# A change to a kernel

A Trainium2 kernel in raw Bass. Each change is traced through the code before it is run; then its result is given, and at the end why.

## The inputs

From the reference program:

~~~python
kernel_name = 'mk_seq_postln_d2_jaxref_r8_9a7290'
~~~

The reference program's inputs, by name, type and shape:

~~~text
L0_attn_hidden_states: float32 [8, 512, 128]
L0_attn_Wq: float32 [128, 1024]
L0_attn_Wk: float32 [128, 1024]
L0_attn_Wv: float32 [128, 1024]
L0_attn_Wo: float32 [1024, 128]
L0_attn_rel_bias_table: float32 [32, 16]
L0_ffn_gate_W: float32 [128, 8]
L0_ffn_gate_b: float32 [8]
L0_ffn_W1: float32 [8, 128, 256]
L0_ffn_b1: float32 [8, 256]
L0_ffn_W2: float32 [8, 256, 128]
L0_ffn_b2: float32 [8, 128]
L0_ffn_ln_gamma: float32 [128]
L0_ffn_ln_beta: float32 [128]
L1_attn_qkv_w: float32 [128, 384]
L1_attn_qkv_b: float32 [384]
L1_attn_qn_scale: float32 [8]
L1_attn_qn_bias: float32 [8]
L1_attn_kn_scale: float32 [8]
L1_attn_kn_bias: float32 [8]
L1_attn_ttt_gate: float32 [128, 512]
L1_attn_ttt_val: float32 [128, 512]
L1_attn_ttt_proj: float32 [512, 128]
L1_attn_proj_w: float32 [128, 128]
L1_attn_proj_b: float32 [128]
L1_ffn_norm_weight: float32 [128]
L1_ffn_router_weight: float32 [16, 128]
L1_ffn_router_bias: float32 [16]
L1_ffn_fc1_weight: float32 [16, 512, 128]
L1_ffn_fc1_bias: float32 [16, 512]
L1_ffn_fc2_weight: float32 [16, 128, 512]
L1_ffn_fc2_bias: float32 [16, 128]
~~~

## The kernel

This version passes the check below. Parts that the changes do not touch are left out, as marked.

~~~python
from contextlib import ExitStack
import math
import numpy as np
import concourse.bass as bass
from concourse import mybir
from concourse.alu_op_type import AluOpType as ALU
F32 = mybir.dt.float32
F32R = mybir.dt.float32r
FP16 = mybir.dt.float16
BF16 = mybir.dt.bfloat16
I32 = mybir.dt.int32
U32 = mybir.dt.uint32
ACT = mybir.ActivationFunctionType
AX = mybir.AxisListType
P = 128
D = 128
# ... lines 17 to 54 left out
def attention(core, ins, keep):
    nc = core.nc
    x, ident, wo, bias = (keep[k] for k in ("x", "ident", "wo", "bias"))
# ... lines 58 to 68 left out
    with ExitStack() as st:
# ... lines 70 to 83 left out
        bank = lambda name: core.ps(st, name, [P, SEQ])
# ... lines 85 to 140 left out
        def _(pe):
# ... lines 142 to 188 left out
            def scores(p, i):
                if is_pair(p):
                    if i == 0:
                        if p == 0:
                            keep_busy(pe, turn_ps[1], ident, 10)
# ... lines 194 to 264 left out
            keep_busy(pe, turn_ps[1], ident, 8)
# ... lines 266 to 270 left out
            keep_busy(pe, turn_ps[1], ident, 12)
# ... lines 272 to 446 left out
    def __init__(self, core, st, scales=1, ends=None):
# ... lines 448 to 500 left out
def keep_busy(pe, bank, ident, n):
    for _ in range(n):
        pe.transpose(bank[:, 0:P], ident[:, :], ident[:, :])
# ... lines 504 to 509 left out
    hot, top, gb, w1, b1_rows, ident = (keep[k] for k in ("hot", "top", "gb", "w1", "b1_rows", "ident"))
# ... lines 511 to 564 left out
        ones, before = core.sb(st, "ones", [P, P]), core.sb(st, "before", [P, P])
# ... lines 566 to 643 left out
            then(dve.tensor_tensor_scan(flat(run[:, :, :]), flat(carry_t[:, :, :]), flat(total[:, :, :]), 0.0, ALU.mult, ALU.add))
            then(dve.tensor_scalar(groups_i[:, :, :], apart(run)[:, :, :, TILES - 1], float(P - 1), None, ALU.add))
            then(dve.tensor_single_scalar(groups_i[:, :, :], groups_i[:, :, :], 7, ALU.arith_shift_right))
            then(dve.tensor_copy(groups[:, :, :], groups_i[:, :, :]))
            then(dve.tensor_tensor_scan(flat(upto[:, :, :]), flat(carry_e[:, :, :]), flat(groups[:, :, :]), 0.0, ALU.mult, ALU.add))
            then(dve.tensor_tensor(base[:, :, :], upto[:, :, :], groups[:, :, :], ALU.subtract))
            then(dve.tensor_tensor(slot[:, :, :], run[:, :, :], total[:, :, :], ALU.subtract))
            then(dve.scalar_tensor_tensor(slot[:, :, :], flat(base[:, :, :]).unsqueeze(2).to_broadcast([P, R * E_0, TILES]), float(P),
                                          slot[:, :, :], ALU.mult, ALU.add))
            then(dve.tensor_tensor(apart(slot), apart(slot), by_expert(before_ps), ALU.add))
            then(dve.tensor_tensor(apart(slot), apart(slot), by_expert(hot), ALU.mult))
            then(dve.tensor_reduce(place[:, :, :], slot[:, :, :].rearrange("p (i e) t -> p i t e", i=R), AX.X, ALU.add))
            then(dve.tensor_copy(place_i[:, :, :], place[:, :, :]))
            then(dve.tensor_single_scalar(digit_i[:, 0, :, :], place_i[:, :, :], P - 1, ALU.bitwise_and))
            then(dve.tensor_copy(low[:, :, :], digit_i[:, 0, :, :]))
            dve.tensor_scalar(minus_low[:, :], low[:, 1, :], -1.0, None, ALU.mult).then_inc(low_ready, 1)
            then(dve.tensor_single_scalar(digit_i[:, 1, :, :], place_i[:, :, :], 7, ALU.arith_shift_right))
            then(dve.tensor_copy(high[:, :, :], digit_i[:, 1, :, :]))
            over = lambda v: v.unsqueeze(2).to_broadcast([P, TILES, K])
            for i in range(R):
                then(dve.tensor_tensor(in_tile[i][:, :, :], over(high[:, i, :]), tile_no[:, :].unsqueeze(1).to_broadcast([P, TILES, K]), ALU.is_equal))
                if i == 0:
                    dve.tensor_tensor(what[0][:, :, 0, :], in_tile[0][:, :, :], over(token_tile[:, :]), ALU.mult).then_inc(what_ready, 1)
                    dve.tensor_scalar(what[0][:, :, 1, :], in_tile[0][:, :, :], token_line[:, 0:1], None, ALU.mult).then_inc(what_ready, 1)
                    dve.tensor_tensor(in_lane[0][:, :, :], low[:, 0, :].unsqueeze(2).to_broadcast([P, TILES, P]),
                                      lane[:, :].unsqueeze(1).to_broadcast([P, TILES, P]), ALU.is_equal).then_inc(in_lane_ready, 1)
                else:
                    dve.tensor_tensor(what[1][:, :, 0, :], in_tile[1][:, :, :], over(high[:, 0, :]), ALU.mult).then_inc(what_ready, 1)
                    dve.tensor_tensor(what[1][:, :, 1, :], in_tile[1][:, :, :], over(low[:, 0, :]), ALU.mult).then_inc(what_ready, 1)
            for i in range(R):
                then(dve.tensor_tensor(owned[:, i, :, :], upto[:, i, :].unsqueeze(1).to_broadcast([P, K, E_0]),
                                       tile_no[:, :].unsqueeze(2).to_broadcast([P, K, E_0]), ALU.is_le))
            then(dve.tensor_reduce(owner[:, :, :], owned[:, :, :, :], AX.X, ALU.add))
            then(dve.tensor_scalar(expert[:, :, :], owner[:, :, :], float(E_0 - 1), None, ALU.min))
            then(dve.tensor_copy(home[:, :], place[:, 1, :]))
            for i in range(R):
                dve.wait_ge(looked_up, i + 1)
                then(dve.tensor_copy(line[i][:, :], back_ps[i][:, 1, :]))
                then(dve.scalar_tensor_tensor(source[:, i, :], back_ps[i][:, 0, :], float(P), line[i][:, :], ALU.mult, ALU.add))
def experts_0(core, keep, i):
    nc = core.nc
    w1, w2, b2, ident = (keep[k] for k in ("w1", "w2", "b2", "ident"))
    source, expert = keep["source"], keep["expert"]
    table, result = (keep["x_rows"], keep["mid_rows"]) if i == 0 else (keep["mid_rows"], keep["last_rows"])
    IN_W, OUT_W = table.shape[1], result.shape[1]
    X_AT, WEIGHT_AT, SUM_AT = (0, D, D) if i == 0 else (D, 2 * D, 0)
    F, ROW_RING, X_RING, W_RING = H_0 // P, 4, 8, 3
    with ExitStack() as st:
        ring = lambda name, shape, k, dt=F32: [core.sb(st, f"{name}{j}", shape, dt) for j in range(k)]
        xg, row = ring("xg", [P, IN_W], X_RING), ring("row", [P, OUT_W], ROW_RING)
        own, xgT, hT, y = ring("own", [P, W1_W], W_RING), ring("xgT", [P, P], 2), ring("hT", [P, F, P], 2), ring("y", [P, D], 2)
        bank = lambda name: [core.ps(st, f"{name}{j}", [P, 512]) for j in range(2)]
        x_ps, y_ps = bank("x_ps"), bank("y_ps")
        h_ps = [[core.ps(st, f"h_ps{j}_{f}", [P, 512]) for f in range(F)] for j in range(2)]
        names = ("x_turned", "x_ready", "own_ready", "h_done", "hT_by_act", "hT_by_dve", "y_done", "y_ready", "row_ready")
        (x_turned, x_ready, own_ready, h_done, hT_by_act, hT_by_dve, y_done, y_ready, row_ready) = (core.sem(n) for n in names)
        gathered, sent = [core.sem(f"gathered{j}") for j in range(X_RING)], [core.sem(f"sent{j}") for j in range(ROW_RING)]
        block = st.enter_context(nc.Block())
        live = lambda m: 0 <= m < SLOT_TILES
        STEPS = SLOT_TILES + 2
        def experts_of(eng, m):
            _, four = nc.values_load_multi_w_load_instructions(
                expert[0:1, i, m:m + 4], engines=[eng.engine], min_val=0, max_val=E_0 - 1,
                skip_runtime_bounds_check_because="places_0 writes the smaller of a count and E_0 - 1")
            return four
        @block.gpsimd
        def _(pool):
            if i == 0:
                pool.wait_ge(keep["x_out"], 64)
            for n in range(SLOT_TILES):
                r = n % X_RING
                if n >= X_RING:
                    pool.wait_ge(row_ready, n - X_RING + 1)
                pool.indirect_dma_start(out=xg[r][:, :], out_offset=None, in_=table,
                                        in_offset=bass.IndirectOffsetOnAxis(ap=source[:, i, n:n + 1], axis=0)).then_inc(gathered[r], 16)
        @block.tensor
        def _(pe):
            def turn_rows(n):
                pe.wait_ge(gathered[n % X_RING], 16 * (n // X_RING + 1))
                if n >= 2:
# ... lines 724 to 748 stand in the diff
                if live(n - 1):
                    first_layer(n - 1)
                if live(n - 2):
                    if (n - 2) % 4 == 0:
                        four = experts_of(pe, n - 2)
                    second_layer(n - 2, four[(n - 2) % 4])
        @block.scalar
        def _(act):
            four = None
            def copy_own(n):
                nonlocal four
                if n % 4 == 0:
                    four = experts_of(act, n)
                if n >= W_RING:
                    act.wait_ge(hT_by_act, n - W_RING + 1)
                    act.wait_ge(hT_by_dve, n - W_RING + 1)
                act.copy(own[n % W_RING][:, :], flat(w1[:, bass.ds(four[n % 4], 1), :])).then_inc(own_ready, 1)
            def hidden(m):
                act.wait_ge(h_done, m + 1)
                if m >= 2:
                    act.wait_ge(y_done, m - 1)
                act.activation(hT[m % 2][:, 0, :], h_ps[m % 2][0][:, 0:P], ACT.Relu,
                               bias=own[m % W_RING][:, H_0:H_0 + 1]).then_inc(hT_by_act, 1)
            if i == 0:
                act.wait_ge(keep["w_in"], 80)
            copy_own(0)
            copy_own(1)
            for n in range(STEPS):
                if live(n):
                    act.wait_ge(x_turned, n + 1)
                    if n >= 2:
                        act.wait_ge(h_done, n - 1)
                    act.copy(xgT[n % 2][:, :], x_ps[n % 2][:, 0:P]).then_inc(x_ready, 1)
                if live(n - 1):
                    hidden(n - 1)
                if live(n + 2):
                    copy_own(n + 2)
        @block.vector
        def _(dve):
            def hidden(m):
                dve.wait_ge(h_done, m + 1)
                if m >= 2:
                    dve.wait_ge(y_done, m - 1)
                dve.tensor_scalar(hT[m % 2][:, 1, :], h_ps[m % 2][1][:, 0:P], own[m % W_RING][:, H_0 + 1:H_0 + 2], 0.0,
                                  ALU.add, ALU.max).then_inc(hT_by_dve, 1)
            def add_row(m, e):
                rows, r = xg[m % X_RING], m % ROW_RING
                x_row, weight = rows[:, X_AT:X_AT + D], rows[:, WEIGHT_AT:WEIGHT_AT + 1]
                dve.wait_ge(y_done, m + 1)
                dve.tensor_tensor(y[m % 2][:, :], y_ps[m % 2][:, 0:D], flat(b2[:, bass.ds(e, 1), :]), ALU.add).then_inc(y_ready, 1)
                dve.wait_ge(y_ready, m + 1)
                if m >= ROW_RING:
                    dve.wait_ge(sent[r], 16 * (m // ROW_RING))
                if i == 0:
                    dve.scalar_tensor_tensor(row[r][:, 0:D], y[m % 2][:, :], 0.5, x_row, ALU.mult, ALU.add)
                    dve.tensor_copy(row[r][:, 2 * D:], rows[:, WEIGHT_AT + 1:])
                dve.scalar_tensor_tensor(row[r][:, SUM_AT:SUM_AT + D], y[m % 2][:, :], weight, x_row, ALU.mult, ALU.add).then_inc(row_ready, 1)
            if i == 0:
                dve.wait_ge(keep["w_in"], 80)
            for n in range(1, STEPS):
                if live(n - 1):
                    hidden(n - 1)
                if live(n - 2):
                    if (n - 2) % 4 == 0:
                        four = experts_of(dve, n - 2)
                    add_row(n - 2, four[(n - 2) % 4])
        @block.sync
        def _(sp):
            for m in range(SLOT_TILES):
                r = m % ROW_RING
                sp.wait_ge(row_ready, m + 1)
                sp.dma_start(result.rearrange("(j p) w -> p j w", p=P)[:, m, :], row[r][:, :]).then_inc(sent[r], 16)
            for r in range(ROW_RING):
                sp.wait_ge(sent[r], 16 * (SLOT_TILES // ROW_RING))
TTT_HEADS, HD = 16, 8
HID = 512
HC = HID // P
def home_ttt(core, st, keep):
    keep["gate"], keep["val"], keep["projT"] = (core.sb(st, n, [P, HID]) for n in ("gate", "valw", "projT"))
    keep["proj"] = core.sb(st, "proj", [P, HC, D])
    keep["v"] = core.sb(st, "v", [P, TILES, D])
    keep["ones"], keep["shift_columns"] = core.sb(st, "ones", [P, P]), core.sb(st, "shift_columns", [P, 2])
    keep["shift"] = core.sb(st, "shift", [P, 2 * D])
    keep["k_parts"] = keep["q_parts"] = [core.sb(st, f"turned_{half}", [P, N_TOK], F32R) for half in ("hi", "lo")]
def finish_and_project(core, ins, keep, gamma, beta):
    nc = core.nc
    x, ident, qk, v, ones, turned = (keep[k] for k in ("x", "ident", "qk", "v", "ones", "k_parts"))
    ALL_W, ALL_B, V_AT, HEADS_2 = 5 * D, 8 * D, 4 * D, 2 * TTT_HEADS
    with ExitStack() as st:
# ... lines 838 to 848 left out
        bank = lambda name: core.ps(st, name, [P, 512])
        x_ps, k_ps, qk_ps, v_ps = bank("x_ps"), bank("k_ps"), [bank(f"qk_ps{i}") for i in range(4)], [bank(f"v_ps{i}") for i in range(2)]
# ... lines 851 to 896 left out
        def _(pe):
            def turn_x(c):
# ... lines 899 to 901 left out
                for j in range(4):
                    mm = pe.transpose(x_ps[:, j * P:(j + 1) * P], x[:, 4 * c + j, :], ident[:, :])
# ... lines 904 to 933 left out
            for i in range(2):
                mm = pe.transpose(x_ps[:, i * P:(i + 1) * P], shift[:, i * D:(i + 1) * D], ident[:, :])
# ... lines 936 to 941 left out
            keep_busy(pe, qk_ps[3], ident, 30)
# ... lines 943 to 954 left out
        def _(act):
# ... lines 956 to 963 left out
            def copy_x(c):
# ... lines 965 to 968 left out
                act.copy(xT[c % 2][:, :], x_ps[:, :]).then_inc(xT_ready, 1)
# ... lines 970 to 994 left out
            for i in range(2):
                act.copy(columns_of[:, i:i + 1], x_ps[:, i * P:i * P + 1]).then_inc(columns_ready, 1)
# ... lines 997 to 1128 left out
def enter_ffn_0(core, ins, keep, gamma, beta):
    nc = core.nc
    x, xT, ident = keep["x"], keep["xT"], keep["ident"]
    w1, w2, b2, gw, gb, g_in, w_in, x_out = (keep[k] for k in ("w1", "w2", "b2", "gw", "gb", "g_in", "w_in", "x_out"))
    LAST = Norms.GROUPS - 1
    with ExitStack() as st:
        norms = Norms(core, st)
        BANKS = 6
        bank = [core.ps(st, f"tt{i}", [P, 4, P]) for i in range(BANKS)]
# ... lines 1138 to 1202 left out
        def _(pe):
# ... lines 1204 to 1214 left out
            def logits(c):
                pe.wait_ge(*copied(c))
                for k in range(4 * c, 4 * c + 4):
                    pe.matmul(keep["logit_ps"][:, k, :], xT[:, k * P:(k + 1) * P], gw[:, :], start=True, stop=True)
                    keep_busy(pe, idle_ps, ident, 1)
            keep_busy(pe, idle_ps, ident, 32)
            for c in range(4):
                turn(c)
                keep_busy(pe, idle_ps, ident, 5)
# ... lines 1224 to 1258 left out
    qk, v, kT, ident = (keep[k] for k in ("qk", "v", "k_parts", "ident"))
# ... lines 1260 to 1422 left out
def newton_schulz(core, keep, grad_ps):
    nc = core.nc
    ident, ones = keep["ident"], keep["ones"]
# ... lines 1426 to 1429 left out
    with ExitStack() as st:
# ... lines 1431 to 1440 left out
        x_ps = [flat(g[:, :, :]) if len(g.shape) == 3 else g[:, :] for g in grad_ps]
        s_ps = [x[:, 0:P] for x in x_ps]
        names = ("copied", "squared", "totals", "rooted", "eps_done", "inv_ready", "turned", "const_ready", "updated",
                 "a_done", "a_ready", "t_ready", "aa_done", "b_ready", "ba_done", "ba_ready",
                 "a2_done", "a2_ready", "t2_ready", "aa2_done", "b2_ready", "g_done", "g_ready",
                 "x_done", "xT_done", "x_ready", "xT_ready")
        (copied, squared, totals, rooted, eps_done, inv_ready, turned, const_ready, updated,
         a_done, a_ready, t_ready, aa_done, b_ready, ba_done, ba_ready,
         a2_done, a2_ready, t2_ready, aa2_done, b2_ready, g_done, g_ready,
         x_done, xT_done, x_ready, xT_ready) = (core.sem(n) for n in names)
# ... lines 1451 to 1456 left out
        def _(act):
            for m in range(M):
                act.activation(first[m], x_ps[m], ACT.Copy, scale=grad_scale).then_inc(copied, 1)
# ... lines 1460 to 1466 left out
            for r in range(PAIRS):
# ... lines 1468 to 1470 left out
                for m in range(M):
                    act.wait_ge(x_done, nth(r, m))
                    act.copy(Xs[r + 1][m][:, :], x_ps[m]).then_inc(x_ready, 1)
        @block.vector
        def _(dve):
# ... lines 1476 to 1520 left out
            for m, w in enumerate((gate, val, projT)):
                dve.wait_ge(x_done, nth(PAIRS, m))
                dve.scalar_tensor_tensor(w[:, :], x_ps[m], -LR, w[:, :], ALU.mult, ALU.add).then_inc(updated, 1)
# ... lines 1524 to 1527 left out
        def _(pe):
# ... lines 1529 to 1542 left out
            for r in range(PAIRS + 1):
                for m in range(M):
                    pe.wait_ge(xT_ready, nth(r, m))
                    if r:
                        pe.wait_ge(x_ready, nth(r - 1, m))
# ... lines 1548 to 1564 left out
                for m in range(M):
# ... lines 1566 to 1570 left out
                    pe.matmul(x_ps[m], left[:, :], Xs[r][m][:, :], start=True, stop=True).then_inc(x_done, 1)
# ... lines 1572 to 1578 left out
CAP = N_TOK // E_1
HALVES = CAP // P
# ... lines 1581 to 1585 left out
    x, qT, wpT, xT, rows, by_expert, ident = (keep[k] for k in ("x", "q_parts", "projT", "xT", "rows", "by_expert", "ident"))
# ... lines 1587 to 1614 left out
        through = lambda n: n < CHUNKS
# ... lines 1616 to 1897 left out
    by_expert, slots, ident = keep["by_expert"], keep["slots"], keep["ident"]
# ... lines 1899 to 1905 left out
        diff, same, before = i32("diff", [P, P]), core.sb(st, "same", [P, P]), core.sb(st, "before", [P, P])
# ... lines 1907 to 2117 left out
def experts_1(core, ins, keep, out):
    nc = core.nc
    x = keep["x"]
    slots, ident, b1_all, b2_all = (keep[k] for k in ("slots", "ident", "b1_all", "b2_all"))
# ... lines 2122 to 2124 left out
    with ExitStack() as st:
# ... lines 2126 to 2130 left out
        h_ps = [core.ps(st, f"eh_ps{i}", [P, 2, CAP]) for i in range(2)]
        x_ps = [core.ps(st, f"x_ps{i}", [P, CAP]) for i in range(2)]
        y_ps = [core.ps(st, f"y_ps{i}", [P, HALVES, D]) for i in range(2)]
        names = ("w_turned", "w1_ready", "w2_ready", "gate_ready", "x_turned", "x_ready", "h_done", "h_ready",
                 "y_done", "y_biased", "y_ready", "scattered")
        (w_turned, w1_ready, w2_ready, gate_ready, x_turned, x_ready, h_done, h_ready,
         y_done, y_biased, y_ready, scattered) = (core.sem(n) for n in names)
# ... lines 2138 to 2169 left out
        def _(pool):
# ... lines 2171 to 2178 left out
            def scatter(m):
# ... lines 2180 to 2183 left out
                pool.wait_ge(y_ready, m + 1)
# ... lines 2185 to 2201 left out
        def _(pe):
# ... lines 2203 to 2215 left out
            def turn_rows(n):
                pe.wait_ge(gathered[n % X_RING], 16 * HALVES * visit(n, X_RING))
                if n >= 2:
                    pe.wait_ge(x_ready, n - 1)
                for a in range(HALVES):
                    mm = pe.transpose(x_ps[n % 2][:, a * P:(a + 1) * P], xe[n % X_RING][:, a, 0:D], ident[:, :])
                mm.then_inc(x_turned, 1)
            def first_layer(n):
                pe.wait_ge(x_ready, n + 1)
                pe.wait_ge(w1_ready, n + 1)
                for c in range(FC):
                    if c % 2 == 0 and n >= 1:
                        pe.wait_ge(h_ready, 2 * n - 1 + c // 2)
                    mm = pe.matmul(h_ps[c // 2][:, c % 2, :], w1T[n % 2][:, c, :], xeT[n % 2][:, :], start=True, stop=True)
                    if c % 2:
                        mm.then_inc(h_done, 1)
            def second_layer(m):
# ... lines 2233 to 2236 left out
                for a in range(HALVES):
                    for c in range(FC):
                        mm = pe.matmul(y_ps[m % 2][:, a, :], hT[m % 2][:, c, a * P:(a + 1) * P], w2T[m % 3][:, c, :], start=(c == 0), stop=(c == FC - 1))
# ... lines 2240 to 2249 left out
        def _(act):
# ... lines 2251 to 2257 left out
            for n in range(E_1):
                if n >= 2:
                    act.wait_ge(y_done, n - 1)
                for c in range(FC):
                    act.wait_ge(h_done, 2 * n + c // 2 + 1)
                    g = act.activation(hT[n % 2][:, c, :], h_ps[c // 2][:, c % 2, :], ACT.Gelu, bias=b1_all[:, FC * n + c:FC * n + c + 1])
# ... lines 2264 to 2279 left out
        def _(dve):
# ... lines 2281 to 2285 left out
            def copy_rows(n):
# ... lines 2287 to 2289 left out
                dve.tensor_copy(xeT[n % 2][:, :], x_ps[n % 2][:, :]).then_inc(x_ready, 1)
                dve.wait_ge(gathered[n % X_RING], 16 * HALVES * visit(n, X_RING))
                dve.tensor_copy(gate[n % X_RING][:, :], xe[n % X_RING][:, :, D + n:D + n + 1].rearrange("p a b -> p (a b)")).then_inc(gate_ready, 1)
            def finish(m):
# ... lines 2294 to 2298 left out
                dve.tensor_tensor(y[r][:, :, :], y_ps[m % 2][:, :, :], b2_all[:, m * D:(m + 1) * D].unsqueeze(1).to_broadcast([P, HALVES, D]),
                                  ALU.add).then_inc(y_biased, 1)
                dve.wait_ge(y_biased, m + 1)
                dve.tensor_tensor(y[r][:, :, :], y[r][:, :, :], gate[m % X_RING][:, :].unsqueeze(2).to_broadcast([P, HALVES, D]), ALU.mult).then_inc(y_ready, 1)
# ... lines 2303 to 2345 left out
    core = Core(nc)
# ... lines 2347 to 2349 left out
            "ident": core.sb(st, "ident", [P, P]),
# ... lines 2351 to 2382 left out
~~~

## The check

Each version is built for the chip and then run in the instruction-level simulator with its race detector on. The run must end, and the outputs must be finite and agree with the reference within bounds. A version can fail by a data race, a semaphore race, a deadlock, NaN or inf, wrong values, a read of memory that it has not written, or a refusal by the build. The simulator fills memory that was never written with NaN and refuses most reads of bytes that still belong to an earlier tile.

## Change 1, to the kernel above

~~~diff
--- before.py
+++ after.py
@@ -724,25 +724,28 @@
                     pe.wait_ge(x_ready, n - 1)
                 pe.transpose(x_ps[n % 2][:, 0:P], xg[n % X_RING][:, 0:D], ident[:, :]).then_inc(x_turned, 1)
             def first_layer(m):
-                pe.wait_ge(own_ready, m + 1)
-                pe.wait_ge(x_ready, m + 1)
                 if m >= 2:
                     pe.wait_ge(hT_by_act, m - 1)
                     pe.wait_ge(hT_by_dve, m - 1)
+                keep_busy(pe, h_ps[m % 2][0], ident, 2)
+                pe.wait_ge(own_ready, m + 1)
+                pe.wait_ge(x_ready, m + 1)
                 for f in range(F):
                     mm = pe.matmul(h_ps[m % 2][f][:, 0:P], own[m % W_RING][:, f * P:(f + 1) * P], xgT[m % 2][:, :], start=True, stop=True)
                 mm.then_inc(h_done, 1)
             def second_layer(m, e):
+                if m >= 2:
+                    pe.wait_ge(y_ready, m - 1)
+                keep_busy(pe, y_ps[m % 2], ident, 2)
                 pe.wait_ge(hT_by_act, m + 1)
                 pe.wait_ge(hT_by_dve, m + 1)
-                if m >= 2:
-                    pe.wait_ge(y_ready, m - 1)
                 for f in range(F):
                     mm = pe.matmul(y_ps[m % 2][:, 0:D], hT[m % 2][:, f, :], w2[:, bass.ds(F * e + f, 1), :].rearrange("p a d -> p (a d)"),
                                    start=(f == 0), stop=(f == F - 1))
                 mm.then_inc(y_done, 1)
             if i == 0:
                 pe.wait_ge(keep["w_in"], 80)
+            keep_busy(pe, y_ps[0], ident, 24)
             for n in range(STEPS):
                 if live(n):
                     turn_rows(n)
~~~

### Trace

1. Hunks in order.
 - `first_layer(m)`: the `hT_by_act`/`hT_by_dve` waits (m >= 2) move above the `own_ready` and `x_ready` waits. `keep_busy(pe, h_ps[m % 2][0], ident, 2)` is inserted between them.
 - `second_layer(m, e)`: the `y_ready` wait moves to the front, followed by `keep_busy(pe, y_ps[m % 2], ident, 2)`, then the `hT_by_act`/`hT_by_dve` waits.
 - Block prologue: `keep_busy(pe, y_ps[0], ident, 24)` after the conditional `w_in` wait.

2. Names and operands. `keep_busy` is a module function issuing `pe.transpose(bank[:, 0:P], ident[:, :], ident[:, :])`. `ident` is unpacked at the top of `experts_0`, and its allocation prints as `core.sb(st, "ident", [P, P])`. The destinations come from `core.ps(..., [P, 512])`; columns 0:128 in fp32 are 512 bytes of one 2 KiB bank. `turn_rows` already performs a transpose of this form with `ident`, so reading SBUF and writing PSUM is legal here. No allocation is added: x_ps 2 + y_ps 2 + h_ps 4 = 8 banks.

3. Does filler overwrite a hidden result still being read? Bank `h_ps[m % 2][0]` is read only by ACT in `hidden(m)`, which increments `hT_by_act` on completion.
 - m=0, 1: no earlier reader in the block.
 - m=2: the filler hits `h_ps[0][0]` after `hT_by_act >= 1`, so `hidden(0)` has finished reading.
 - m=5: bank `h_ps[1][0]`, wait 4, so `hidden(3)` is complete.
 - m=SLOT_TILES-1: wait SLOT_TILES-2, the count reached by `hidden(SLOT_TILES-3)`, same parity.
 The moved wait stands before the filler, so it guards the new write. DVE reads `h_ps[..][1]`, a different bank.

4. Does the filler reach a y bank too early? The reader is DVE's `tensor_tensor(y[m % 2]..., y_ps[m % 2]...)` with `.then_inc(y_ready, 1)`. At m=2, `y_ready >= 1` means `add_row(0)` has read `y_ps[0]`. At m=3, 2 covers `y_ps[1]`; at m=7, 6 covers `add_row(5)`. The `pe.wait_ge(y_ready, m - 1)` line now precedes the filler, which settles it.

5. Could a filler land between a real matmul and its reader? On PE, trip n runs `turn_rows(n)`, `first_layer(n-1)`, `second_layer(n-2)`. At n=3 the order is x_ps[1], filler h_ps[0][0], the h_ps[0] matmuls, filler y_ps[1], the y_ps[1] matmuls. Meanwhile DVE may read `y_ps[0]` from m=0, and ACT may read `h_ps[1][0]` from m=1: other banks. The next filler on `y_ps[0]` is m=2, behind `y_ready >= 1`. No filler separates f=0 from f=1 of one accumulation.

6. Do the transposes corrupt the sum? Identity values sit in the bank when `start=(f == 0)` arrives; `first_mm` clears the bits and overwrites, then f=1 adds. The Trainium skill's PSUM page says matmuls complete in program order, so filler writes land before the real ones. Each h matmul has `start=True`. The value is unchanged.

7. Prologue, i=0: 24 transposes to `y_ps[0]`, then 2 more at `second_layer(0)`; its first reader waits for `y_done >= 1`, which only the real matmul raises. The filler carries no increment, so every semaphore count stays as it was.

8. Prologue, i=1: no PE wait precedes it. Could DVE of the i=0 block still be reading that physical bank? The previous block is closed with its ExitStack before the second call. The code depends on that boundary in printed lines: for i=1, `copy_own(0)` writes `own[0]` with no wait, although i=0's PE and DVE read such buffers to the end, and SP closes the block by waiting on every `sent[r]`, which serves the next block's gathers only if the boundary joins engines. That bank handover is therefore ordered by the block end. `ident` is constant by then.

9. Can reordering waits deadlock? Within `first_layer` PE issues no increment between the moved waits, so the set required before the matmul is the same four. At m=2, `hT_by_act >= 1` needs h_done 1, already issued. In `second_layer(2)`, `y_ready >= 1` needs y_done 1 from trip n=2. No wait depends on the later waits of its own call.

10. Dependents of PE increments: ACT's `xgT` overwrite waits on `h_done >= n - 1`, and hT overwrite on `y_done >= m - 1`; both come from real matmuls after their reads of xgT and hT. `experts_of(pe, ...)` stays before `second_layer`, untouched.

11. Weighing: no fault is found. The riskiest new access is the unguarded i=1 prologue write to `y_ps[0]`, resting on the block boundary; next is the filler into `y_ps[m % 2]`, closed by the raised `y_ready` wait. The version is expected to pass.

Verdict before the run: it passes the check (chance of passing: 95 in 100).

### Result

The version passed the check. It also gave the right result on a Trainium2 chip.

## Why change 1 passed

A near version failed with a data race:

~~~text
PsumBankConflict: PSUM bank conflict (core 0): Activation READ(x_ps1_244) and the earlier PE WRITE(x_ps1_244) both use PSUM bank 1, partitions 0-31, and nothing orders them: the earlier instruction is PE instruction #6195 and engine Activation is only synchronized with PE instructions through #6193.
Prior Instruction I-15634 :  PE Matmult out=[dt.float32@x_ps1_244_set+128:[[512, 128], [1, 128]]] in=[dt.float32@ident_2_set:[[128, 128], [1, 128]], dt.float32@ident_2_set:[[128, 128], [1, 128]]] start_tensor_calc=True stop_tensor_calc=True is_transpose=True tile_size=(128, 128) tile_position=(0, 0) 
[cut]
~~~

From that version to this one:

~~~diff
--- before.py
+++ after.py
@@ -725,17 +725,19 @@
                 pe.transpose(x_ps[n % 2][:, 0:P], xg[n % X_RING][:, 0:D], ident[:, :]).then_inc(x_turned, 1)
             def first_layer(m):
-                pe.wait_ge(own_ready, m + 1)
-                pe.wait_ge(x_ready, m + 1)
                 if m >= 2:
                     pe.wait_ge(hT_by_act, m - 1)
                     pe.wait_ge(hT_by_dve, m - 1)
+                keep_busy(pe, h_ps[m % 2][0], ident, 2)
+                pe.wait_ge(own_ready, m + 1)
+                pe.wait_ge(x_ready, m + 1)
                 for f in range(F):
                     mm = pe.matmul(h_ps[m % 2][f][:, 0:P], own[m % W_RING][:, f * P:(f + 1) * P], xgT[m % 2][:, :], start=True, stop=True)
                 mm.then_inc(h_done, 1)
             def second_layer(m, e):
+                if m >= 2:
+                    pe.wait_ge(y_ready, m - 1)
+                keep_busy(pe, y_ps[m % 2], ident, 2)
                 pe.wait_ge(hT_by_act, m + 1)
                 pe.wait_ge(hT_by_dve, m + 1)
-                if m >= 2:
-                    pe.wait_ge(y_ready, m - 1)
                 for f in range(F):
                     mm = pe.matmul(y_ps[m % 2][:, 0:D], hT[m % 2][:, f, :], w2[:, bass.ds(F * e + f, 1), :].rearrange("p a d -> p (a d)"),
@@ -744,13 +746,11 @@
             if i == 0:
                 pe.wait_ge(keep["w_in"], 80)
-            keep_busy(pe, y_ps[1][:, D:], ident, 24)
+            keep_busy(pe, y_ps[0], ident, 24)
             for n in range(STEPS):
                 if live(n):
                     turn_rows(n)
                 if live(n - 1):
-                    keep_busy(pe, x_ps[n % 2][:, P:], ident, 2)
                     first_layer(n - 1)
                 if live(n - 2):
-                    keep_busy(pe, y_ps[n % 2][:, D:], ident, 2)
                     if (n - 2) % 4 == 0:
                         four = experts_of(pe, n - 2)
~~~

The x, h and y banks lie in separate `[P, 512]` fp32 tensors of 2 KiB, one PSUM bank each, and the fillers share banks that other engines read. The riskiest place in the loop is a filler landing while ACT or DVE still reads that bank. In `first_layer`, `pe.wait_ge(hT_by_act, m - 1)` stands before the filler on `h_ps[m % 2][0]`; at m=2 it demands that `hidden(0)`, the last reader, has completed. In `second_layer`, `pe.wait_ge(y_ready, m - 1)` does the same for `y_ps[m % 2]` and `add_row(m - 2)`. The real matmuls follow in PE order, start with `start=True`, and alone raise `h_done` and `y_done`.

The near version ran `keep_busy(pe, x_ps[n % 2][:, P:], ident, 2)` right after `turn_rows(n)`. The transpose inside `turn_rows(n)` raises `x_turned`, which releases ACT to read columns 0:128 of the same bank, and the filler had no wait on `x_ready`. The message names this pair: the write at `x_ps1_244_set+128` is PE #6195, while Activation is synchronized only through #6193. Disjoint columns do not help. The message and the Trainium skill's PSUM page agree on the rule: ordering goes by bank and quadrant, not by address. The passing version puts no filler in an x bank.

The trace in hindsight. The forecast was right. Steps 3 and 4 decided it: each tied the filler's bank to its last reader and to the raised wait, and the recounted cases m=2, 3, 5 and 7 hold. Step 5 correctly kept fillers away from the banks being read. Step 8 inferred the i=1 handover of `y_ps[0]` from the block end, since no printed wait covers it; its claim about the final `sent[r]` waits is an inference too. The simulator pass shows no race reported there, and the chip run gave the right result.

To carry over. When filler transposes are added to keep PE busy, find the last and next access by another engine, read or write, to the whole PSUM bank, not to the columns written, and check that a wait that covers the last one's completion, or a block end or other draining barrier after it, stands before the filler, and that the increment which releases the next one comes after the filler.
